# A change to a kernel

A Trainium2 kernel in raw Bass. Each change is traced through the code before it is run; then its result is given, and at the end why.

## The inputs

From the reference program:

~~~python
kernel_name = 'mk_cond_resid_d4_seqx_r4_aa3ea5'
~~~

The reference program's inputs, by name, type and shape:

~~~text
x: float32 [32, 256, 256]
fside_BxSxS_0: float32 [32, 256, 256]
itok_B_18_1004: int32 [32]
itok_B_0_8: int32 [32]
itok_B_0_7: int32 [32]
itok_B_0_2: int32 [32]
L0_cond_Wq: float32 [256, 256]
L0_cond_bq: float32 [256]
L0_cond_Wk: float32 [256, 256]
L0_cond_bk: float32 [256]
L0_cond_Wv: float32 [256, 256]
L0_cond_bv: float32 [256]
L0_cond_Wo: float32 [256, 256]
L0_cond_bo: float32 [256]
L0_cond_b_prev: float32 [1, 1, 256]
L0_cond_b_self: float32 [1, 1, 256]
L1_cond_W1: float32 [10, 256, 64]
L1_cond_b1: float32 [10, 64]
L1_cond_W2: float32 [10, 64, 256]
L1_cond_b2: float32 [10, 256]
L1_cond_gamma: float32 [10, 256]
L1_cond_beta: float32 [10, 256]
L2_cond_weight: float32 [8, 256, 256]
L2_cond_bias: float32 [8, 256]
L3_cond_W1: float32 [256, 64]
L3_cond_b1: float32 [64]
L3_cond_v: float32 [64]
~~~

## The kernel

This version passes the check below. Parts that the changes do not touch are left out, as marked.

~~~python
from contextlib import ExitStack
import numpy as np
import concourse.bass as bass
from concourse import mybir
F32 = mybir.dt.float32
F32R = mybir.dt.float32r
I32 = mybir.dt.int32
ALU = mybir.AluOpType
ACT = mybir.ActivationFunctionType
AX = mybir.AxisListType
B, S, D = 32, 256, 256
H, DH = 16, 16
P = 128
NC2 = D // P
PAIRS = H // 2
PH = PAIRS // 2
A1 = 64
LANG, SUBJ, KINDS = 10, 8, 3
VW = 32
NX = D + A1
NEG = -1e30
EPS = 1e-5
SCALE = 1.0 / 4.0
UNITS = 16
SPLIT = ((0, 0), (0, 1), (1, 0))
SK = 16 * (2 * (3 + 3) + 1)
FIRST, LAST = 6, 28
PIECES = [
# ... lines 29 to 34 left out
NAMES = [n for _, n, _, _ in PIECES]
def done(b, per=1, nth=None):
    nth = per if nth is None else nth
    if isinstance(b, int):
        return 0 if b < 0 else B * per if b >= B else b * per + nth
    return b * per + nth
def loaded(b, par):
    return max(0, 8 * (b - par) + 16) if isinstance(b, int) else 8 * (b - par) + 16
def before(b, unit):
    if isinstance(b, int):
        return max(0, min(b, B) * UNITS + unit) if b < B else B * UNITS
    return b * UNITS + unit
def block4(nc: bass.Bass, x, xsT, lens, lang, subj, kind, wq, bq, wk, bk, wv, bv, wo, bo, bprev,
# ... lines 48 to 50 left out
    with ctx:
        def sb(name, shape, dt=F32):
            return ctx.enter_context(nc.sbuf_tensor(name, shape, dt))
        def pb(name):
            return ctx.enter_context(nc.psum_tensor(name, [P, 512], F32))
        sems = {}
        def sem(name):
            if name not in sems:
                sems[name] = ctx.enter_context(nc.semaphore(name))
            return sems[name]
        qst = [sb(f"qst{i}", [P, PAIRS, 2 * S], F32R) for i in range(2)]
        kst = [sb(f"kst{i}", [P, PAIRS, S], F32R) for i in range(2)]
        xsin = [sb(f"xsin{i}", [P, 2, NC2, S]) for i in range(2)]
        xin, sin = [a[:, 0] for a in xsin], [a[:, 1] for a in xsin]
# ... lines 65 to 109 left out
        rstd = sb("rstd", [P, 2])
        mhalf = sb("mhalf", [P, 2])
        yn = sb("yn", [P, 2, D])
        yg = yn
# ... lines 114 to 131 left out
        W = {n: [sb(f"W{n}{r}", [P, NC2, D], F32R) for r in range(2)] for n in ("q", "k", "v", "o")}
# ... lines 133 to 146 left out
        NCAT = len(lcat)
# ... lines 148 to 159 left out
        SN = [pb(f"SN{i}") for i in range(2)]
        ST = [pb(f"ST{i}") for i in range(2)]
        PV = pb("PV")
        M = [pb(f"M{i}") for i in range(3)]
        bank = {n: M[k] for _, n, _, k in PIECES if k < 3} | {"q": PV, "x2T": PV}
        lws_d = nc.dram_tensor("lws", [SUBJ, P, 2 * NC2 * NX], F32, kind="Internal").ap()
        lbs_d = nc.dram_tensor("lbs", [SUBJ, NX], F32, kind="Internal").ap()
        mrow_d = nc.dram_tensor("mrows", [B, S], F32, kind="Internal").ap()
        lwst = [lwp[:, :, :, :], kst[1][:, :, :].rearrange("p a n -> p (a n)")[:, 0:2 * NC2 * NX].rearrange(
            "p (r c n) -> p r c n", r=2, c=NC2)]
        xsT3 = xsT.rearrange("b a (c p) n -> b p a c n", p=P)
# ... lines 171 to 189 left out
        WL = 19
        def at_work(t):
            if not isinstance(t, int):
                return dict.fromkeys("ABCEFG", True)
            return {n: 0 <= t + o < B for n, o in zip("ABCEFG", (2, 1, 0, -1, -2, -3))}
        def steps(eng, step):
            step(-1, 1)
            eng.wait_ge(tables, 1)
            for t in range(0, FIRST):
                step(t, t % 2)
            with eng.Fori(FIRST, LAST, 2) as t:
                step(t, 0)
                step(t + 1, 1)
            for t in range(LAST, B + 3):
                step(t, t % 2)
        def tokens(a):
            return a.rearrange("(c p) n -> p c n", p=P)
        @block.sync
        def _(sp):
# ... lines 209 to 225 left out
            def load_other(j):
                sp.dma_start(lcat[j % NCAT][:, :, 0:D], tokens(lwT[j])).then_inc(ld_lc[j % NCAT], 16)
# ... lines 228 to 234 left out
            def which(k, b, most):
                return sp.value_load(idx[0:1, k, bass.ds(b, 1)], min_val=0, max_val=most)
            def stack_q(half, b, par):
# ... lines 238 to 241 left out
                for e in range(2):
                    for r in range(3):
                        row = 48 * e + 16 * r
                        sp.dma_start(qst[par][row:row + 16, pairs, e * S:e * S + S].bitcast(F32),
                                     qp[r % 2][at, e, :].bitcast(F32)).then_inc(sem(f"stack{half}"), 16)
                sp.dma_start(kst[par][96:97, pairs, :].bitcast(F32),
                             mrow_d[bass.ds(b, 1), :].unsqueeze(1).to_broadcast([1, PH, S])).then_inc(
                                 sem(f"stack{half}"), 16)
            def stack_k(half, b, par):
                at, pairs = slice(64 * half, 64 * half + 64), slice(PH * half, PH * half + PH)
                sp.wait_ge(saved, 32)
                sp.wait_ge(sem("ksplit"), done(b))
                for e in range(2):
                    for r in range(3):
                        row = 48 * e + 16 * r
                        sp.dma_start(kst[par][row:row + 16, pairs, :].bitcast(F32),
                                     kp[r // 2][at, e, :].bitcast(F32)).then_inc(sem(f"stack{half}"), 16)
            def step(t, par):
# ... lines 260 to 264 left out
                if on["C"]:
                    sp.wait_ge(saved, 32)
                    sp.wait_ge(sem("mrow1"), done(t))
                    sp.dma_start(qst[par][97:98, PH:PAIRS, :].bitcast(F32), mrow[:, :, :].bitcast(F32)).then_inc(sem("mput1"), 16)
                if not isinstance(t, int) or 2 <= t + 3 < B:
                    sp.wait_ge(saved, 32)
# ... lines 271 to 294 left out
                if on["B"]:
                    sp.wait_ge(saved, 32)
                    sp.wait_ge(sem("mrow0"), done(t + 1))
                    sp.dma_start(qst[odd][97:98, 0:PH, :].bitcast(F32), mrow[:, :, :].bitcast(F32)).then_inc(sem("mput0"), 16)
                if on["A"]:
                    stack_k(0, t + 2, par)
# ... lines 301 to 341 left out
        def _(pe):
            def three(dst, left, right):
                n = 0
                for c in range(NC2):
                    for a, b in SPLIT:
                        last = nc.tensor.matmul(dst, left(a, c), right(b, c), start=n == 0, stop=n == 5)
                        n += 1
                return last
            def turn(dst, src):
                for c in range(NC2):
                    for i in range(2):
                        last = nc.tensor.transpose(dst[:, c * S + i * P:c * S + i * P + P],
                                                   src[:, i, c * P:c * P + P], ident[:])
                return last
# ... lines 356 to 368 left out
            READER = {"q": ("qf", 1, 1), "k": ("kf", 1, 1), "ks": ("prod", 1, 1), "v": ("v", 1, 1),
# ... lines 370 to 375 left out
            def step(t, par):
# ... lines 377 to 408 left out
                def unit(s):
                    pair, half = s // 2, s % 2
                    if on["C"]:
                        if s == 0 or s == UNITS // 2:
                            pe.wait_ge(sem(f"mput{s // 8}"), done(t, 16))
                        pe.wait_ge(sem("exp_done"), before(t, s - 1) if s else before(t - 1, UNITS - 1))
                        nc.tensor.matmul(ST[s % 2][:], kst[par][0:98, pair, half * P:half * P + P],
                                         qst[par][0:98, pair, :], start=True, stop=True).then_inc(sem("st_ready"), 1)
                    if on["B"]:
                        if s == 0 or s == UNITS // 2:
                            pe.wait_ge(sem(f"stack{s // 8}"), done(t + 1, SK))
                        pe.wait_ge(sem("maxed"), before(t + 1, s - 1) if s else before(t, UNITS - 1))
                        for e in range(2):
                            last = nc.tensor.matmul(SN[s % 2][:, e * S:e * S + S],
                                                    qst[odd][0:97, pair, e * S + half * P:e * S + half * P + P],
                                                    kst[odd][0:97, pair, :], start=True, stop=True)
                        last.then_inc(sem("sn_ready"), 1)
                def rows_of_maxima(half, b, i):
                    free(f"m{half}")
                    pe.wait_ge(sem(f"mneg{half}"), done(b))
                    for c in range(2):
                        last = nc.tensor.transpose(bank[f"m{half}"][0:8, c * P:c * P + P],
                                                   mneg[i][:, c, 8 * half:8 * half + 8].bitcast(F32), ident[:])
                    last.then_inc(sem(f"m{half}_pe"), 1)
                def project(name, w, src):
                    for e in range(2):
                        last = three(bank[name][:, e * S:e * S + S], lambda r, c: w[r][:, c, e * P:e * P + P],
                                     lambda r, c: src[r][:, c, :])
                    last.then_inc(sem(f"{name}_pe"), 1)
                def values(name, left, w):
                    for i in range(2):
                        last = three(bank[name][:, i * D:i * D + D], lambda r, c: left[r][:, c, i * P:i * P + P],
                                     lambda r, c: w[r][:, c, :])
                    last.then_inc(sem(f"{name}_pe"), 1)
                def queries_back(i):
                    free(f"num{i}")
                    pe.wait_ge(sem("pvt"), done(t - 1, 2))
                    for g in range(4):
                        last = nc.tensor.transpose(bank[f"num{i}"][:, g * P:g * P + P],
                                                   pvt[:, g, i * P:i * P + P], ident[:])
                    last.then_inc(sem("num_pe"), 1)
                def linear(i):
                    free(f"lin{i}")
                    pe.wait_ge(sem("x2Thi"), done(t - 2))
                    pe.wait_ge(sem("x2Tlo"), done(t - 2))
                    pe.wait_ge(sem("ld_lw"), done(t - 2, 16))
                    three(bank[f"lin{i}"][:, 0:NX], lambda r, c: x2T[r][:, c, i * P:i * P + P],
                          lambda r, c: lwp[:, r, c, :]).then_inc(sem("lin"), 1)
                unit(0)
                if on["B"]:
                    free("ks")
                    project("ks", W["k"], ss[odd])
                if on["C"]:
                    rows_of_maxima(1, t, par)
                unit(1)
                if on["E"]:
                    group(3, t - 1, odd)
                if on["F"]:
                    free("h")
                    pe.wait_ge(sem("x1Thi"), done(t - 2))
                    pe.wait_ge(sem("x1Tlo"), done(t - 2))
                    pe.wait_ge(sem("wlo"), done(t - 2))
                    pe.wait_ge(sem("wsplit"), done(t - 2))
                    three(bank["h"][:, 0:S], lambda r, c: w1p[r][:, c, :, :].rearrange("p a n -> p (a n)"),
                          lambda r, c: x1T[r][:, c, :]).then_inc(sem("h_pe"), 1)
                unit(2)
                unit(3)
                if on["A"]:
                    free("q")
                    pe.wait_ge(sem("shi"), done(t + 2))
                    pe.wait_ge(sem("ssplit"), done(t + 2))
                    project("q", W["q"], ss[par])
                if on["E"]:
                    queries_back(0)
                if on["G"]:
                    free("srep")
                    pe.wait_ge(sem("sc"), done(t - 3))
                    for i in range(2):
                        last = nc.tensor.transpose(bank["srep"][:, i * P:i * P + P],
                                                   sc[:, i:i + 1].to_broadcast([P, P]), ident[:])
                    last.then_inc(sem("srep_pe"), 1)
                unit(4)
                if on["E"]:
                    queries_back(1)
                unit(5)
                if on["C"]:
                    group(0, t, par)
                if on["F"]:
                    free("ad")
                    pe.wait_ge(sem("hhi"), done(t - 2))
                    pe.wait_ge(sem("hlo"), done(t - 2))
                    for i in range(2):
                        for r in range(2):
                            last = nc.tensor.matmul(bank["ad"][:, i * D:i * D + D], hst[:, i * P:i * P + P],
                                                    w2p[r][:], start=r == 0, stop=r == 1)
                    last.then_inc(sem("ad_pe"), 1)
                unit(6)
                if on["A"]:
                    free("k")
                    pe.wait_ge(sem("xhi"), done(t + 2))
                    pe.wait_ge(sem("xsplit"), done(t + 2))
                    project("k", W["k"], xs[par])
                unit(7)
                if on["G"]:
                    free("pT")
                    pe.wait_ge(sem("pe3"), done(t - 3, 2))
                    turn(bank["pT"], pe3).then_inc(sem("pT_pe"), 1)
                unit(8)
                if on["B"]:
                    free("ss")
                    pe.wait_ge(sem("phi"), done(t + 1))
                    pe.wait_ge(sem("psplit"), done(t + 1))
                    for i in range(2):
                        n = 0
                        for e in range(2):
                            for r in range(2):
                                last = nc.tensor.matmul(bank["ss"][:, i * H:i * H + H],
                                                        pp[r][:, e, i * P:i * P + P], headsr[:, e, :],
                                                        start=n == 0, stop=n == 3)
                                n += 1
                    last.then_inc(sem("ss_pe"), 1)
                if on["B"]:
                    free("v")
                    values("v", xs[odd], W["v"])
                unit(9)
                if on["E"]:
                    free("aT")
                    pe.wait_ge(sem("att"), done(t - 1))
                    turn(bank["aT"], att).then_inc(sem("aT_pe"), 1)
                if on["C"]:
                    group(1, t, par)
                unit(10)
                if on["G"]:
                    free("pool")
                    pe.wait_ge(sem("p3T"), done(t - 3))
                    for i in range(2):
                        for c in range(2):
                            last = nc.tensor.matmul(bank["pool"][:, i * D:i * D + D], p3T[:, c, i * P:i * P + P],
                                                    x3[:, c, 0:D], start=c == 0, stop=c == 1)
                    last.then_inc(sem("pool_pe"), 1)
                if on["B"]:
                    rows_of_maxima(0, t + 1, odd)
                unit(11)
                if on["F"]:
                    free("x2T")
                    pe.wait_ge(sem("x2"), done(t - 2))
                    turn(bank["x2T"], x2).then_inc(sem("x2T_pe"), 1)
                if on["E"]:
                    free("wo")
                    pe.wait_ge(sem("aThi"), done(t - 1))
                    pe.wait_ge(sem("aTlo"), done(t - 1))
                    values("wo", aT, W["o"])
                unit(12)
                if on["B"]:
                    free("vs")
                    values("vs", ss[odd], W["v"])
                unit(13)
                if on["C"]:
                    group(2, t, par)
                unit(14)
                if on["F"]:
                    linear(0)
                if on["E"]:
                    free("x1T")
                    pe.wait_ge(sem("x1"), done(t - 1))
                    turn(bank["x1T"], x1).then_inc(sem("x1T_pe"), 1)
                unit(15)
                if on["F"]:
                    linear(1)
            for j in range(SUBJ):
                i = j % 2
                if j == 2:
                    pe.wait_ge(ready, 1)
                    step(-2, 0)
                pe.wait_ge(eyed, j + 1)
                if j >= 2:
                    pe.wait_ge(cat, j - 1)
                for hc in range(NC2):
                    for oc in range(NC2):
                        last = nc.tensor.matmul(SN[i][:, hc * A1:hc * A1 + A1], lwn[i][:, oc, hc * P:hc * P + P],
                                                w3s[:, oc, :], start=oc == 0, stop=oc == 1)
                last.then_inc(fold, 1)
            pe.wait_ge(cat, SUBJ)
            steps(pe, step)
        @block.gpsimd
        def _(pool):
            nc.gpsimd.memset(qst[1][0:96].bitcast(F32), 0.0).then_inc(sem("pool_set"), 1)
            nc.gpsimd.memset(mhalf[:], -0.5).then_inc(sem("pool_set"), 1)
            pool.wait_ge(sem("pool_set"), 2)
            def hi(dst, src):
                pool.sem_inc(sem("waited_pool"), 1)
                return nc.gpsimd.tensor_scalar(dst, src, 1.0, 0.0, ALU.mult, ALU.add)
            def lo(dst, src, high):
                return nc.gpsimd.tensor_tensor(dst, src, high.bitcast(F32), ALU.subtract)
            def step(t, par):
                on = at_work(t)
                if on["A"]:
                    pool.wait_ge(sem("shi"), done(t + 2))
                    pool.wait_ge(sem("vs_pe"), done(t))
                    lo(ss[par][1][:], sin[par], ss[par][0][:]).then_inc(sem("ssplit"), 1)
                if on["B"]:
                    pool.wait_ge(sem("prod"), done(t + 1))
                    pool.wait_ge(sem("ss_pe"), done(t))
                    hi(pp[0][:], pr[:]).then_inc(sem("phi"), 1)
                    pool.wait_ge(sem("phi"), done(t + 1))
                    lo(pp[1][:], pr[:], pp[0][:]).then_inc(sem("psplit"), 1)
                if on["A"]:
                    pool.wait_ge(sem("xhi"), done(t + 2))
                    pool.wait_ge(sem("v_pe"), done(t))
                    lo(xs[par][1][:], xin[par], xs[par][0][:]).then_inc(sem("xsplit"), 1)
                if on["E"]:
                    pool.wait_ge(sem("nv"), done(t - 1, 2))
                    pool.wait_ge(sem("rec"), done(t - 1, 2))
                    nc.gpsimd.tensor_tensor(att[:].rearrange("p c (h d) -> p c h d", d=DH),
                                            nv[:].rearrange("p c (h d) -> p c h d", d=DH),
                                            rec[:].unsqueeze(3).to_broadcast([P, 2, H, DH]),
                                            ALU.mult).then_inc(sem("att"), 1)
                if on["A"]:
                    pool.wait_ge(sem("qf"), done(t + 2))
                    pool.wait_ge(sem("stack0"), done(t + 1, SK))
                    pool.wait_ge(sem("stack1"), done(t + 1, SK))
                    hi(qp[0][:], qf[:]).then_inc(sem("qhi"), 1)
                    pool.wait_ge(sem("qhi"), done(t + 2))
                    lo(qp[1][:], qf[:], qp[0][:]).then_inc(sem("qsplit"), 1)
                if on["F"]:
                    pool.wait_ge(sem("var"), done(t - 2))
                    pool.wait_ge(sem("normed"), done(t - 3))
                    pool.sem_inc(sem("waited_pool"), 1)
                    nc.gpsimd.tensor_scalar(veps[:], mv[:, :, 1], 1.0, EPS, ALU.mult, ALU.add).then_inc(sem("veps"), 1)
                    pool.wait_ge(sem("veps"), done(t - 2))
                    nc.gpsimd.tensor_tensor(rstd[:], veps[:], mhalf[:], ALU.pow).then_inc(sem("rstd"), 1)
                if on["C"]:
                    pool.wait_ge(sem("eself"), done(t))
                    pool.wait_ge(sem("vself"), done(t))
                    pool.wait_ge(sem("nv"), done(t - 2, 2))
                    nc.gpsimd.tensor_tensor(tv[par][:].rearrange("p c (h d) -> p c h d", d=DH),
                                            vself[:].rearrange("p c (h d) -> p c h d", d=DH),
                                            eself[par][:].unsqueeze(3).to_broadcast([P, 2, H, DH]),
                                            ALU.mult).then_inc(sem("tv"), 1)
                if on["A"]:
                    pool.wait_ge(sem("kf"), done(t + 2))
                    hi(kp[0][:], kf[:]).then_inc(sem("khi"), 1)
                if on["F"]:
                    pool.wait_ge(sem("normed"), done(t - 2))
                    pool.wait_ge(sem("ld_ga"), done(t - 2, 16))
                    nc.gpsimd.tensor_tensor(yg[:], yn[:], gar[:].unsqueeze(1).to_broadcast([P, 2, D]),
                                            ALU.mult).then_inc(sem("gained"), 1)
                if on["A"]:
                    pool.wait_ge(sem("khi"), done(t + 2))
                    lo(kp[1][:], kf[:], kp[0][:]).then_inc(sem("ksplit"), 1)
                if on["E"]:
                    pool.wait_ge(sem("ld_xr"), done(t - 1, 16))
                    nc.gpsimd.tensor_tensor(xb[:], xr[:], bop[:].unsqueeze(1).to_broadcast([P, 2, D]),
                                            ALU.add).then_inc(sem("xb"), 1)
                    pool.wait_ge(sem("ld_wad"), done(t - 1, 16))
                    pool.wait_ge(sem("h_pe"), done(t - 2))
                    pool.wait_ge(sem("ad_pe"), done(t - 2))
                    twice = w1raw.unsqueeze(2).to_broadcast([P, NC2, 2, A1])
                    hi(w1p[0][:], twice).then_inc(sem("whi"), 1)
                    hi(w2p[0][:], w2raw).then_inc(sem("whi"), 1)
                    pool.wait_ge(sem("whi"), done(t - 1, 2))
                    lo(w1p[1][:], twice, w1p[0][:]).then_inc(sem("wlo"), 1)
                    lo(w2p[1][:], w2raw, w2p[0][:]).then_inc(sem("wsplit"), 1)
                    pool.wait_ge(sem("x1"), done(t - 1))
                    pool.wait_ge(sem("ld_b"), done(t - 1, 32))
                    pool.wait_ge(sem("y"), done(t - 2))
                    nc.gpsimd.tensor_tensor(x1b2[:], x1[:], b2r[:].unsqueeze(1).to_broadcast([P, 2, D]),
                                            ALU.add).then_inc(sem("x1b2"), 1)
                    pool.wait_ge(sem("x2"), done(t - 2))
                    nc.gpsimd.tensor_tensor(x1be[:], x1[:], ber[:].unsqueeze(1).to_broadcast([P, 2, D]),
                                            ALU.add).then_inc(sem("x1sum"), 1)
            pool.wait_ge(ld_w, 16 * WL)
            for j in range(SUBJ):
                if j == 2:
                    pool.wait_ge(ready, 1)
                    step(-2, 0)
                i = j % NCAT
                pool.wait_ge(ld_lc[i], 16 * (j // NCAT + 1))
                nc.gpsimd.tensor_tensor(lcat[i][:, :, 0:D], lcat[i][:, :, 0:D], eye2[:], ALU.add).then_inc(eyec, 1)
            steps(pool, step)
        @block.scalar
        def _(act):
            def copy(dst, src, bias=0.0):
                return nc.scalar.activation(dst, src, ACT.Identity, bias=bias)
            def halves(name):
                return bank[name][:].rearrange("p (c q) -> p c q", c=2)
            def step(t, par):
                on = at_work(t)
                odd = 1 - par
                def unit(s):
                    if not on["C"]:
                        return
                    g, kb = s // 4, s % 2
                    act.wait_ge(sem("st_ready"), before(t, s + 1))
                    if s % 4 == 0:
                        act.wait_ge(sem("pv_done"), max(0, 4 * t + g - 1) if isinstance(t, int) else 4 * t + g - 1)
                    nc.scalar.activation(pt[:, g % 2, kb, 2 * (s // 2 % 2):2 * (s // 2 % 2) + 2, :],
                                         ST[s % 2][:].rearrange("p (h q) -> p h q", h=2), ACT.Exp,
                                         scale=SCALE).then_inc(sem("exp_done"), 1)
                def groups(b, k):
                    act.wait_ge(sem("pv_done"), done(b, 4, 2 * k + 2))
                    act.wait_ge(sem("num_pe"), done(b - 1, 2))
                    copy(pvt[:, 2 * k:2 * k + 2, :], PV[:].rearrange("p (g q) -> p g q", g=2)).then_inc(sem("pvt"), 1)
                unit(0)
                if on["A"]:
                    act.wait_ge(sem(f"ld_xs{par}"), loaded(t + 2, par))
                    act.wait_ge(sem("vs_pe"), done(t))
                    copy(ss[par][0][:], sin[par]).then_inc(sem("shi"), 1)
                if on["C"]:
                    act.wait_ge(sem("m1_pe"), done(t))
                    act.wait_ge(sem("mput0"), done(t, 16))
                    copy(mrow[:], bank["m1"][0:PAIRS, 0:S].rearrange("p (c q) -> p c q", c=2)).then_inc(sem("mrow1"), 1)
                    act.wait_ge(sem("earg"), done(t))
                    act.wait_ge(sem("tv"), done(t - 2))
                    act.wait_ge(sem("tot"), done(t - 2, 2))
                    nc.scalar.activation(eself[par][:], earg[:], ACT.Exp, scale=SCALE).then_inc(sem("eself"), 1)
                unit(1)
                if on["E"]:
                    groups(t - 1, 1)
                if on["G"]:
                    act.wait_ge(sem("x3"), done(t - 3, 2))
                    act.wait_ge(sem("tvv"), done(t - 4))
                    nc.scalar.activation(th[:], x3[:, :, D:NX], ACT.Tanh).then_inc(sem("tanh"), 1)
                unit(2)
                if on["F"]:
                    act.wait_ge(sem("h_pe"), done(t - 2))
                    act.wait_ge(sem("ad_pe"), done(t - 3))
                    act.wait_ge(sem("ld_wad"), done(t - 2, 16))
                    nc.scalar.activation(hst[:], bank["h"][:, 0:S], ACT.Relu, bias=b1c[:, 0:1]).then_inc(sem("hhi"), 1)
                if on["A"]:
                    act.wait_ge(sem(f"ld_xs{par}"), loaded(t + 2, par))
                    act.wait_ge(sem("v_pe"), done(t))
                    copy(xs[par][0][:], xin[par]).then_inc(sem("xhi"), 1)
                unit(3)
                if on["A"]:
                    act.wait_ge(sem("q_pe"), done(t + 2))
                    act.wait_ge(sem("qsplit"), done(t + 1))
                    act.wait_ge(sem("prod"), done(t + 1))
                    for e in range(2):
                        copy(qf[:, e, :], bank["q"][:, e * S:e * S + S], bqc[:, e:e + 1]).then_inc(sem("qe" if e == 0 else "qf"), 1)
                unit(4)
                unit(5)
                if on["G"]:
                    act.wait_ge(sem("nm3"), done(t - 3))
                    act.wait_ge(sem("pT_pe"), done(t - 4))
                    act.wait_ge(sem("r3"), done(t - 4))
                    for i in range(2):
                        nc.scalar.activation(pe3[:, i, :], msc[:, i, :], ACT.Exp, bias=nm3[:, i:i + 1],
                                             accum_out=sum3[:, i:i + 1]).then_inc(sem("pe3"), 1)
                unit(6)
                unit(7)
                if on["A"]:
                    act.wait_ge(sem("k_pe"), done(t + 2))
                    act.wait_ge(sem("ksplit"), done(t + 1))
                    for e in range(2):
                        copy(kf[:, e, :], bank["k"][:, e * S:e * S + S], bkc[:, e:e + 1]).then_inc(sem("ke" if e == 0 else "kf"), 1)
                unit(8)
                if on["G"]:
                    act.wait_ge(sem("pT_pe"), done(t - 3))
                    act.wait_ge(sem("pool_pe"), done(t - 4))
                    copy(p3T[:], halves("pT")).then_inc(sem("p3T"), 1)
                unit(9)
                if on["B"]:
                    act.wait_ge(sem("v_pe"), done(t + 1))
                    act.wait_ge(sem("pv_done"), done(t - 1, 4))
                    copy(vaug[odd][:, :, :, 0:DH],
                         bank["v"][:].rearrange("p (c h d) -> p c h d", c=2, d=DH)).then_inc(sem("v"), 1)
                if on["E"]:
                    act.wait_ge(sem("aT_pe"), done(t - 1))
                    act.wait_ge(sem("wo_pe"), done(t - 2))
                    copy(aT[0][:], halves("aT")).then_inc(sem("aThi"), 1)
                unit(10)
                if on["C"]:
                    groups(t, 0)
                unit(11)
                if on["F"]:
                    act.wait_ge(sem("x2T_pe"), done(t - 2))
                    act.wait_ge(sem("lin"), done(t - 3, 2))
                    copy(x2T[0][:], halves("x2T")).then_inc(sem("x2Thi"), 1)
                if on["B"]:
                    act.wait_ge(sem("m0_pe"), done(t + 1))
                    act.wait_ge(sem("mput1"), done(t, 16))
                    copy(mrow[:], bank["m0"][0:PAIRS, 0:S].rearrange("p (c q) -> p c q", c=2)).then_inc(sem("mrow0"), 1)
                unit(12)
                unit(13)
                if on["B"]:
                    act.wait_ge(sem("vs_pe"), done(t + 1))
                    act.wait_ge(sem("tv"), done(t))
                    copy(vself[:], halves("vs")).then_inc(sem("vself"), 1)
                unit(14)
                if on["E"]:
                    act.wait_ge(sem("x1T_pe"), done(t - 1))
                    act.wait_ge(sem("h_pe"), done(t - 2))
                    copy(x1T[0][:], halves("x1T")).then_inc(sem("x1Thi"), 1)
                unit(15)
            for j in range(SUBJ):
                i = j % 2
                if j == 2:
                    act.wait_ge(ready, 1)
                    step(-2, 0)
                act.wait_ge(fold, j + 1)
                if j >= 2:
                    act.wait_ge(lsplit, j - 1)
                    act.wait_ge(lsaved[i], 16 * (j // 2))
                if j == 0:
                    act.wait_ge(ready, 1)
                m = lcat[j % NCAT]
                copy(m[:, :, D:NX], SN[i][:, 0:2 * A1].rearrange("p (c n) -> p c n", c=NC2)).then_inc(cat, 1)
                act.wait_ge(cat, j + 1)
                act.wait_ge(eyec, j + 1)
                copy(lwst[i][:, 0], m).then_inc(lhi, 1)
            steps(act, step)
        @block.vector
        def _(dve):
            def wide(n):
                return bank[n][:].rearrange("p (c q) -> p c q", c=2)
            link = sem("set_dve_order")
            n_link = [0]
            def after(ins):
                n_link[0] += 1
                ins.then_inc(link, 1)
                dve.wait_ge(link, n_link[0])
            nc.vector.memset(qst[0][0:96].bitcast(F32), 0.0).then_inc(link, 1)
            nc.vector.memset(kst[0][96:98].bitcast(F32), 1.0).then_inc(link, 1)
            for i in range(2):
                nc.vector.memset(qst[i][96:98].bitcast(F32), 1.0).then_inc(link, 1)
                nc.vector.memset(vaug[i][:, :, :, DH + 1:VW], 0.0).then_inc(link, 1)
                nc.vector.memset(vaug[i][:, :, :, DH:DH + 1], 1.0).then_inc(link, 1)
            n_link[0] += 8
            dve.wait_ge(link, n_link[0])
            dve.wait_ge(ld_w, 16 * WL)
            after(nc.vector.tensor_copy(lenf[:], leni[:]))
            nc.vector.tensor_scalar(mrows, kid, lenf[:, 0:1], NEG, ALU.is_ge, ALU.mult).then_inc(sem("mask_split"), 1)
            for n in ("q", "k", "v", "o"):
                after(nc.vector.tensor_copy(W[n][0][:], raw[n]))
                after(nc.vector.tensor_tensor(W[n][1][:], raw[n], W[n][0][:].bitcast(F32), ALU.subtract))
            after(nc.vector.tensor_copy(headsr[:], heads[:]))
            for c in range(NC2):
                nc.vector.tensor_copy(bvb[:, c, :], bcol[:, 8 + c:9 + c].to_broadcast([P, P])).then_inc(set_dve, 1)
            dve.wait_ge(set_pe, 1)
            bias = M[0]
            after(nc.vector.tensor_tensor(bqc[:], bias[:, 0:2], bcol[:, 0:2], ALU.add))
            after(nc.vector.tensor_tensor(bkc[:], bias[:, 2:4], bcol[:, 2:4], ALU.add))
            after(nc.vector.tensor_tensor(bsc[:], bias[:, 4:6], bcol[:, 2:4], ALU.add))
            after(nc.vector.tensor_tensor(bop[:], M[1][:, 0:D], bos, ALU.add))
            nc.vector.tensor_tensor(btab[:, D:NX], M[2][0:SUBJ, 0:A1], b3s, ALU.add).then_inc(sem("btab"), 1)
            nc.vector.memset(rec[:], 0.0).then_inc(link, 1)
            n_link[0] += 1
            dve.wait_ge(link, n_link[0])
            dve.wait_ge(sem("btab"), 1)
            dve.sem_inc(ready, 1)
            def eye(j):
                dve.wait_ge(ld_ln[j % 2], 16 * (j // 2 + 1))
                nc.vector.tensor_tensor(lwn[j % 2], lwn[j % 2], eye2[:], ALU.add).then_inc(eyed, 1)
            eye(0)
            for j in range(SUBJ):
                i = j % 2
                if j + 1 < SUBJ:
                    eye(j + 1)
                dve.wait_ge(lhi, j + 1)
                nc.vector.tensor_tensor(lwst[i][:, 1], lcat[j % NCAT], lwst[i][:, 0].bitcast(F32),
                                        ALU.subtract).then_inc(lsplit, 1)
            for i in range(2):
                dve.wait_ge(lsaved[i], 16 * SUBJ // 2)
            dve.wait_ge(saved, 32)
            nc.vector.memset(kst[1][96:98].bitcast(F32), 1.0).then_inc(tables, 1)
            dve.wait_ge(tables, 1)
            dve.wait_ge(sem("ld_v3"), 32)
            def step(t, par):
                on = at_work(t)
                odd = 1 - par
                def maxima(half, b, i):
                    hs = slice(8 * half, 8 * half + 8)
                    dve.wait_ge(sem("nself"), done(b))
                    dve.wait_ge(sem("maxed"), before(b, 8 * half + 8))
                    dve.wait_ge(sem(f"m{half}_pe"), done(b - 2))
                    return nc.vector.scalar_tensor_tensor(out=mneg[i][:, :, hs], in0=mx[i][:, :, hs], scalar=-1.0,
                                                          in1=nself[i][:, :, hs], op0=ALU.mult, op1=ALU.min)
                def unit(s):
                    if not on["B"]:
                        return
                    dve.wait_ge(sem("sn_ready"), before(t + 1, s + 1))
                    if s < 2:
                        dve.wait_ge(sem("earg"), done(t - 1))
                    nc.vector.tensor_reduce(out=mx[odd][:, s % 2, 2 * (s // 2):2 * (s // 2) + 2],
                                            in_=SN[s % 2][:].rearrange("p (h k) -> p h k", h=2),
                                            op=ALU.max, axis=AX.X).then_inc(sem("maxed"), 1)
                def low(dst, name, high):
                    return nc.vector.tensor_tensor(dst[:], wide(name), high[:].bitcast(F32), ALU.subtract)
                def numerators(i):
                    v4 = bank[f"num{i}"][:].rearrange("p (h w) -> p h w", w=VW)
                    dve.wait_ge(sem("num_pe"), done(t - 1, 2, i + 1))
                    dve.wait_ge(sem("eself"), done(t - 1))
                    dve.wait_ge(sem("tv"), done(t - 1))
                    dve.wait_ge(sem("aT_pe"), done(t - 2))
                    nc.vector.tensor_tensor(tot[:, i, :], v4[:, :, DH], eself[odd][:, i, :],
                                            ALU.add).then_inc(sem("tot"), 1)
                    nc.vector.tensor_tensor(nv[:, i, :].rearrange("p (h d) -> p h d", d=DH), v4[:, :, 0:DH],
                                            tv[odd][:, i, :].rearrange("p (h d) -> p h d", d=DH),
                                            ALU.add).then_inc(sem("nv"), 1)
                    dve.wait_ge(sem("tot"), done(t - 1, 2, i + 1))
                    nc.vector.reciprocal(rec[:, i, :], tot[:, i, :]).then_inc(sem("rec"), 1)
                def third(i, b):
                    dve.wait_ge(sem("lin"), done(b, 2, i + 1))
                    dve.wait_ge(sem("ld_lb"), done(b, 16))
                    dve.wait_ge(sem("tanh"), done(b - 1))
                    dve.wait_ge(sem("pool_pe"), done(b - 1))
                    dve.wait_ge(sem("outs"), done(b - 1, 2))
                    nc.vector.tensor_tensor(x3[:, i, :], bank[f"lin{i}"][:, 0:NX], lbr[:],
                                            ALU.add).then_inc(sem("x3"), 1)
                if on["C"]:
                    maxima(1, t, par).then_inc(sem("mneg1"), 1)
                    dve.wait_ge(sem("mneg1"), done(t))
                    dve.wait_ge(sem("mneg0"), done(t))
                    dve.wait_ge(sem("eself"), done(t - 1))
                    nc.vector.tensor_tensor(earg[:], mneg[par][:].bitcast(F32), nself[par][:],
                                            ALU.subtract).then_inc(sem("earg"), 1)
                unit(0)
                if on["G"]:
                    third(1, t - 3)
                unit(1)
                if on["B"]:
                    dve.wait_ge(sem("ks_pe"), done(t + 1))
                    dve.wait_ge(sem("qf"), done(t + 1))
                    dve.wait_ge(sem("qe"), done(t + 1))
                    dve.wait_ge(sem("psplit"), done(t))
                    for e in range(2):
                        nc.vector.scalar_tensor_tensor(out=pr[:, e, :], in0=bank["ks"][:, e * S:e * S + S],
                                                       scalar=bsc[:, e:e + 1], in1=qf[:, e, :], op0=ALU.add,
                                                       op1=ALU.mult).then_inc(sem("pr0" if e == 0 else "prod"), 1)
                unit(2)
                if on["G"]:
                    dve.wait_ge(sem("tanh"), done(t - 3))
                    dve.wait_ge(sem("sc"), done(t - 4))
                    nc.vector.tensor_tensor(tvv[:], th[:], v3r[:], ALU.mult).then_inc(sem("tvv"), 1)
                    dve.wait_ge(sem("tvv"), done(t - 3))
                    dve.wait_ge(sem("srep_pe"), done(t - 4))
                    nc.vector.tensor_reduce(out=sc[:], in_=tvv[:], op=ALU.add, axis=AX.X).then_inc(sem("sc"), 1)
                unit(3)
                if on["F"]:
                    dve.wait_ge(sem("hhi"), done(t - 2))
                    dve.wait_ge(sem("hlo"), done(t - 3))
                    nc.vector.tensor_scalar(hf[64:128, :], bank["h"][64:128, 0:S], b1c[64:128, 0:1], 0.0,
                                            ALU.add, ALU.max).then_inc(sem("hf"), 1)
                    dve.wait_ge(sem("hf"), done(t - 2))
                    nc.vector.tensor_tensor(hst[64:128, :], hf[64:128, :], hst[64:128, :].bitcast(F32),
                                            ALU.subtract).then_inc(sem("hlo"), 1)
                unit(4)
                if on["G"]:
                    dve.wait_ge(sem("srep_pe"), done(t - 3))
                    dve.wait_ge(sem("ld_pm"), done(t - 3, 16))
                    dve.wait_ge(sem("pe3"), done(t - 4, 2))
                    nc.vector.tensor_tensor(msc[:], bank["srep"][:, 0:S].unsqueeze(1).to_broadcast([P, 2, S]),
                                            pm[:, :, 0:S], ALU.add).then_inc(sem("masked"), 1)
                if on["E"]:
                    numerators(0)
                unit(5)
                if on["E"]:
                    numerators(1)
                if on["G"]:
                    dve.wait_ge(sem("masked"), done(t - 3))
                    nc.vector.tensor_reduce(out=nm3[:], in_=msc[:], op=ALU.max, axis=AX.X,
                                            negate=True).then_inc(sem("nm3"), 1)
                unit(6)
                if on["F"]:
                    dve.wait_ge(sem("ad_pe"), done(t - 2))
                    dve.wait_ge(sem("x1b2"), done(t - 2))
                    nc.vector.tensor_tensor(y[:], wide("ad"), x1b2[:], ALU.add).then_inc(sem("y"), 1)
                    dve.wait_ge(sem("y"), done(t - 2))
                    for i in range(2):
                        nc.vector.bn_stats(st[:, i, :], y[:, i, :]).then_inc(sem("st"), 1)
                    dve.wait_ge(sem("st"), done(t - 2, 2))
                    dve.wait_ge(sem("veps"), done(t - 3))
                    dve.sem_inc(sem("waited_dve"), 1)
                    nc.vector.bn_aggr(mv[:, 0, :], st[:, 0, :]).then_inc(sem("va"), 1)
                    nc.vector.bn_aggr(mv[:, 1, :], st[:, 1, :]).then_inc(sem("var"), 1)
                unit(7)
                unit(8)
                if on["B"]:
                    dve.wait_ge(sem("ss_pe"), done(t + 1))
                    dve.wait_ge(sem("earg"), done(t - 1))
                    nc.vector.tensor_scalar(nself[odd][:], bank["ss"][:, 0:2 * H].rearrange("p (c h) -> p c h", c=2),
                                            -1.0, None, ALU.mult).then_inc(sem("nself"), 1)
                if on["F"]:
                    dve.wait_ge(sem("rstd"), done(t - 2))
                    dve.wait_ge(sem("x2"), done(t - 3))
                    dve.wait_ge(sem("var"), done(t - 2))
                    dve.wait_ge(sem("va"), done(t - 2))
                    for i in range(2):
# ... lines 998 to 1050 left out
def kernel(**a):
    import concourse.bacc as bacc
    from concourse.bass_utils import run_bass_kernel_spmd
    def c(v):
        return np.ascontiguousarray(v)
# ... lines 1056 to 1064 left out
    wad = np.concatenate([ins["L1_cond_W1"].reshape(LANG, NC2, P, A1).transpose(0, 2, 1, 3).reshape(LANG, P, -1),
                          np.tile(ins["L1_cond_W2"], (1, 2, 1)), np.tile(ins["L1_cond_b1"], (1, 2))[:, :, None]], -1)
    data = {
# ... lines 1068 to 1082 left out
        "kidx": np.tile(np.arange(S, dtype=np.float32), (B, 1)), "pmask": pmask,
    }
    nc = bacc.Bacc("TRN2", target_bir_lowering=False, num_devices=1)
    aps = [nc.dram_tensor(f"in_{n}", v.shape, mybir.dt.from_np(v.dtype), kind="ExternalInput").ap()
           for n, v in data.items()]
    o = nc.dram_tensor("out_0", (B, S, D), F32, kind="ExternalOutput").ap()
# ... lines 1089 to 1096 left out
~~~

## The check

Each version is built for the chip and then run in the instruction-level simulator with its race detector on. The run must end, and the outputs must be finite and agree with the reference within bounds. A version can fail by a data race, a semaphore race, a deadlock, NaN or inf, wrong values, a read of memory that it has not written, or a refusal by the build. The simulator fills memory that was never written with NaN and refuses most reads of bytes that still belong to an earlier tile. The race detector takes semaphore waits and drains, with what follows from them, as order. Queue order serves between TensorE's matmuls and transposes, except in the row-tile case below; on another engine it does not order a compute instruction's write after an earlier compute instruction's read, whatever the distance. It also counts as data races, when nothing orders them, two engines on one PSUM bank and 32-partition quadrant, reads included; two matmuls from different row tiles of one tiling mode into one bank and quadrant; and two Pool instructions in which different Q7 cores both read or both write the same 16 partitions, the cores being counted from each operand's start partition. A wait on an engine's compute instruction covers its earlier compute instructions. Most reads of SBUF or PSUM bytes last written under another tensor's name are refused, padding included.

## Change 1, to the kernel above

~~~diff
--- before.py
+++ after.py
@@ -593,8 +593,11 @@
         @block.gpsimd
         def _(pool):
             nc.gpsimd.memset(qst[1][0:96].bitcast(F32), 0.0).then_inc(sem("pool_set"), 1)
+            nc.gpsimd.memset(kst[0][96:98].bitcast(F32), 1.0).then_inc(sem("pool_set"), 1)
+            for i in range(2):
+                nc.gpsimd.memset(qst[i][96:98].bitcast(F32), 1.0).then_inc(sem("pool_set"), 1)
             nc.gpsimd.memset(mhalf[:], -0.5).then_inc(sem("pool_set"), 1)
-            pool.wait_ge(sem("pool_set"), 2)
+            pool.wait_ge(sem("pool_set"), 5)
             def hi(dst, src):
                 pool.sem_inc(sem("waited_pool"), 1)
                 return nc.gpsimd.tensor_scalar(dst, src, 1.0, 0.0, ALU.mult, ALU.add)
@@ -829,12 +832,10 @@
                 ins.then_inc(link, 1)
                 dve.wait_ge(link, n_link[0])
             nc.vector.memset(qst[0][0:96].bitcast(F32), 0.0).then_inc(link, 1)
-            nc.vector.memset(kst[0][96:98].bitcast(F32), 1.0).then_inc(link, 1)
             for i in range(2):
-                nc.vector.memset(qst[i][96:98].bitcast(F32), 1.0).then_inc(link, 1)
                 nc.vector.memset(vaug[i][:, :, :, DH + 1:VW], 0.0).then_inc(link, 1)
                 nc.vector.memset(vaug[i][:, :, :, DH:DH + 1], 1.0).then_inc(link, 1)
-            n_link[0] += 8
+            n_link[0] += 5
             dve.wait_ge(link, n_link[0])
             dve.wait_ge(ld_w, 16 * WL)
             after(nc.vector.tensor_copy(lenf[:], leni[:]))
~~~

### Trace

1. The hunks.
- Hunk 1, `pool`: adds three memsets of 1.0, on `kst[0][96:98]`, `qst[0][96:98]` and `qst[1][96:98]`, between the memsets of `qst[1][0:96]` and `mhalf`. Each increments `pool_set`, and the wait goes from 2 to 5.
- Hunk 2, `dve`: removes the same three memsets with their increments of `link`. `n_link[0] += 8` becomes `+= 5`.

2. Counts. `pool_set` gets 1 + 1 + 2 + 1 = 5 increments, and the wait for 5 needs all of them. `link` gets one from `qst[0][0:96]` and two on each of two trips, also 5. The later `after` calls count on from `n_link[0]`, so they wait for 6, 7 and upward. No wait went with the removed lines.

3. Legality. The operands are SBUF tensors viewed as F32, starting at partition 96 with 2 partitions. Pool already runs `memset` on such a view of `qst[1]`. No PSUM is touched and no space is added.

4. Do different Q7 cores write the same 16 partitions? The check counts cores from each operand's start partition.
- `qst[1][0:96]` starts at 0, so cores 0 to 5 write partitions 0 to 95, core 0 taking 0–15.
- `mhalf[:]` starts at 0 with 128 partitions, so core 6 writes 96–111.
- Each new memset starts at 96, so its partitions 96 and 97 count as core 0.

5. The pairs.
- The three new memsets all use core 0 on group 96–111, so they agree among themselves.
- Against `qst[1][0:96]` the groups are disjoint.
- Against `mhalf` the case differs: core 0 writes in group 96–111 in `memset(qst[i][96:98]...)`, and core 6 writes in that group in the next instruction, `nc.gpsimd.memset(mhalf[:], -0.5)`.

6. Is that pair ordered? No wait stands between the last new memset and the `mhalf` memset; the only one, `pool.wait_ge(sem("pool_set"), 5)`, follows both. The Trainium skill, in GPSIMD Engine Reference, states that consecutive Pool instructions are no barrier between the cores, since each core starts its next instruction once its own share is done. The bytes differ, but the check's rule is worded by 16 partitions and not by bytes. The old pair, `qst[1][0:96]` and `mhalf`, both started at 0 and kept each core on its own group. The new pair meets the rule on every schedule, within Pool's first five instructions.

7. Later Pool work. The wait for 5 precedes the `lcat` additions and every `step`, so none of them can overlap the new memsets.

8. Does the mask DMA into `kst[0][96:97]` follow the memset? It stands in `stack_q`, whose first lines are left out, so its own waits are not known. It reads `qp`, which Pool writes in `step(-2, 0)` after the wait for 5, signalled by `qhi` and `qsplit`. A wait on those would carry the order; the printed lines do not show one.

9. The DMAs into `qst[par][97:98]`. The first, for half 0 at t = -1 into `qst[0]`, waits on `mrow0` at `done(0)` = 1. That comes through `m0_pe`, `mneg0`, `nself` and `ss_pe`, and TensorE issues the `ss` matmuls after `pe.wait_ge(sem("psplit"), done(t + 1))`. `psplit` is a Pool increment after the wait for 5, which orders this DMA and all later ones.

10. TensorE reads of rows 96 and 97. The first is `qst[odd][0:97, ...]` with `kst[odd][0:97, ...]` in `unit(0)` at t = -1, with par = 1 and odd = 0. Before it TensorE ran `step(-2, 0)`, where `pe.wait_ge(sem("ssplit"), done(t + 2))` asks for 1. Pool raises `ssplit` after its wait for 5, so the ones are in place, under the same tensor names. Reads at t = 14 and t = 31 come later still.

11. `kst[1]`. Its rows 96 and 97 stay with VectorE after `dve.wait_ge(saved, 32)`, and `tables` still signals them. The `ready` increment no longer covers the moved memsets, and steps 9 and 10 replace that chain.

12. Weighing. The counts agree, the values are unchanged and the printed readers are ordered. The order of step 8 is unseen and would come later in any case. The pair in step 6 is met first and does not depend on timing: core 0 and core 6 both write group 96–111 with no wait between them. The forecast is a data race on Pool. The remaining doubt is whether the detector applies the rule to writes in different tensors.

Verdict before the run: it fails with a data race (chance of passing: 20 in 100).

### Result

The version failed with a data race.

~~~text
RaceCondition: Serialization hazard (Pool instruction with Q7 core 0 writing SBUF partitions 96-111 then Pool instruction with Q7 core 6 writing SBUF partitions 96-111): the earlier instruction is Pool instruction #8 and engine Pool is only synchronized with Pool instructions through #4 when the current instruction issues; two Q7 cores both reading, or both writing, the same 16 SBUF partitions at the same time can corrupt data and hang the Pool engine (seen on trn2 hardware). Make the Pool engine wait for the earlier instruction's completion before it issues the current one.
Earlier instruction:
I-5818 :  PL Memset out=[dt.float32@qst1_set+393216:[[4096, 2], [1, 4096]]] mode=Const constant=1065353216  update:S[pool_set]++1
Current instruction:
I-5819 :  PL Memset out=[dt.float32@mhalf_set:[[2, 128], [1, 2]]] mode=Const constant=3204448256  update:S[pool_set]++1
~~~

## Trying a fix

Step 6 found it. Pool instruction #8 is the last new memset, on `qst[1][96:98]`: core 0, partitions 96-111. The current instruction is the `mhalf` memset: core 6, same group. Pool was synchronized only through #4. A wait for 4 between them supplies the completion and covers all three new memsets.

~~~diff
--- before.py
+++ after.py
@@ -597,4 +597,5 @@
             for i in range(2):
                 nc.gpsimd.memset(qst[i][96:98].bitcast(F32), 1.0).then_inc(sem("pool_set"), 1)
+            pool.wait_ge(sem("pool_set"), 4)
             nc.gpsimd.memset(mhalf[:], -0.5).then_inc(sem("pool_set"), 1)
             pool.wait_ge(sem("pool_set"), 5)
~~~

Before `mhalf`, `pool_set` gets 1 + 1 + 2 = 4 increments, none depending on the later one, so the wait for 4 ends and covers every new memset. The wait for 5 still covers all five. Earlier pairs use disjoint groups or the same core, and later work starts after that wait. The remaining risk is the mask DMA in `stack_q`, whose waits are left out; a wait on `qsplit` there is likely and would order it. Chance of passing: 90 in 100.

The patched version passed the check.

The run confirms that a wait for 4 before the `mhalf` memset closes the race, and shows no second fault; the patched version was not run on a chip. The patch cures the fault: core 6 writes its group only after core 0 is done. It gives up the overlap of the `mhalf` memset with the four before it and keeps the whole change. Placing `mhalf` second, then a wait for 2, would also separate the cores. The forecast's wait on `qsplit` in `stack_q` guesses at left-out lines.

## Why change 1 failed

The rule comes from the check and the message: two different cores must not both read, or both write, the same 16 partitions unordered, whichever tensors hold the bytes. The `mhalf` memset also stands in the original kernel. Its one neighbour there, on `qst[1][0:96]`, starts at partition 0 as well, so each group had one core. By the message, such an overlap can corrupt data and hang Pool on trn2; a chip was not run.

The trace in hindsight. The forecast was right. Steps 4 to 6 decided it. One detail does not hold: step 6 puts the pair "within Pool's first five instructions", while the message numbers the earlier one Pool instruction #8; the two are the fourth and fifth memsets of the printed Pool block. The result settles the doubt of step 12: the detector applies the rule across tensors, here `qst1` and `mhalf`. Step 8 also says of the mask DMA that it reads `qp`, which does not hold: its printed source is `mrow_d`, and it is the row DMAs before it in `stack_q` that read `qp`. The order that step 8 asks about rested on the left-out head of `stack_q` and could not be settled from the printed lines. The patched version keeps the same memsets on Pool and leaves `stack_q` alone, and the simulator found no race there. The trace named no second fault.

To carry over. When an instruction moves to Pool, count its Q7 cores from the operand's start partition and compare them with those of every Pool instruction not yet ordered against it, in any tensor. Where two different cores both read or both write the same 16 partitions, look for a semaphore wait or a drain between the two instructions, not only after both.
